# A change to a kernel

A Trainium2 kernel in raw Bass for eight cores. Each change is traced through the code before it is run; then its result is given, and at the end why.

## The inputs

From the reference program:

~~~python
kernel_name = 'mk_sandwich_d1_jaxref_4096_a152df'
def setup_inputs(seed: int = 0):
    np.random.seed(seed)
    _w = jnp.asarray
    def _L0_attn_setup():
        import jax, jax.numpy as jnp
        import numpy as np
        BH = 32
        BW = 32
        key = jax.random.key(seed)
        k1, k2, k3, k4 = jax.random.split(key, 4)
        B, S, K, N = (2, 2048, 4096, 4096)
        data = jax.random.normal(k1, (B, S, K), dtype=jnp.float32)
        weight = jax.random.normal(k2, (N, K), dtype=jnp.float32) * 0.02
        bias = jax.random.normal(k3, (N,), dtype=jnp.float32) * 0.02
        Nb, Kb = (N // BH, K // BW)
        block_on = jax.random.uniform(k4, (Nb, Kb)) < 0.3
        mask = jnp.repeat(jnp.repeat(block_on, BH, axis=0), BW, axis=1).astype(jnp.int32)
        return {'data': data, 'mask': mask, 'weight': weight, 'bias': bias}
    _L0_attn_in = _L0_attn_setup()
    def _L0_ffn_setup():
        import jax, jax.numpy as jnp
        import numpy as np
        NUM_EXPERTS = 4
        HIDDEN = 4096
        RANK = 8
        ALPHA = 8.0
        SCALE = ALPHA / RANK
        key = jax.random.key(seed)
        ks = jax.random.split(key, 6)
        B, T, H, E, R = (4, 4096, HIDDEN, NUM_EXPERTS, RANK)
        x = jax.random.normal(ks[0], (B, T, H), dtype=jnp.float32)
        W_up = jax.random.normal(ks[1], (H, H), dtype=jnp.float32) / np.sqrt(H)
        gate_w = jax.random.normal(ks[2], (E, H), dtype=jnp.float32) / np.sqrt(H)
        expert_bias = jnp.zeros((E,), dtype=jnp.float32)
        lora_A = jax.random.normal(ks[3], (E, R, H), dtype=jnp.float32) / np.sqrt(H)
        lora_B = jax.random.normal(ks[4], (E, H, R), dtype=jnp.float32) * 0.01
        return {'x': x, 'W_up': W_up, 'gate_w': gate_w, 'expert_bias': expert_bias, 'lora_A': lora_A, 'lora_B': lora_B}
    _L0_ffn_in = _L0_ffn_setup()
    _d = {
        "L0_attn_data": _L0_attn_in["data"],
        "L0_attn_mask": _L0_attn_in["mask"],
        "L0_attn_weight": _L0_attn_in["weight"],
        "L0_attn_bias": _L0_attn_in["bias"],
        "L0_ffn_W_up": _L0_ffn_in["W_up"],
        "L0_ffn_gate_w": _L0_ffn_in["gate_w"],
        "L0_ffn_expert_bias": _L0_ffn_in["expert_bias"],
        "L0_ffn_lora_A": _L0_ffn_in["lora_A"],
        "L0_ffn_lora_B": _L0_ffn_in["lora_B"],
    }
    _x0 = _d["L0_attn_data"]
    _d["L0_attn_data"] = jax.random.normal(jax.random.fold_in(jax.random.key(seed), 1), (1, 8192, 4096), dtype=_x0.dtype)
    del _x0
    return _d
~~~

## The kernel

This version passes the check below.

~~~python
import numpy as np
import ml_dtypes
from contextlib import ExitStack
import concourse.bass as bass
import concourse.mybir as mybir
from concourse.bass_utils import run_bass_kernel_spmd
F32 = mybir.dt.float32
BF16 = mybir.dt.bfloat16
I32 = mybir.dt.int32
AF = mybir.ActivationFunctionType
ALU = mybir.AluOpType
AX = mybir.AxisListType
D = 4096
T = 1024
TC = 8
KC = 32
JN = 16
NS = 256
HALF = 2048
NCORES = 8
CK = 8
CW = CK * NS
NCH = JN * KC // CK
RING = 12
HEAD = 6
FIRST = [(0, 0), (1, 0), (0, 1), (1, 1), (2, 0), (2, 1)] + [(j, i) for i in range(2, 5) for j in range(3)] + \
    [(0, 5), (1, 5), (0, 6), (2, 5), (1, 6), (0, 7), (2, 6), (1, 7), (2, 7)]
LAST = [(12, 0), (13, 0), (15, 0), (12, 1), (13, 1), (15, 1), (12, 2), (14, 0), (13, 2), (14, 1), (15, 2), (14, 2)] + \
    [(j, i) for i in range(3, 8) for j in (12, 13, 14, 15)]
XBUF = [0, 1, 2, 0, 3, 1, 4, 0, 5, 1, 2, 3, 4, 0, 5, 1]
XUSE = [XBUF[:n].count(XBUF[n]) for n in range(16)]
ATTN = [(j, i) for j in range(JN) for i in range(TC)]
FFN = FIRST + [(j, i) for j in range(3, 12) for i in range(TC)] + LAST
NB = len(ATTN)
POS = {(3, j, i): s for s, (j, i) in enumerate(ATTN)}
POS.update({(5, j, i): NB + s for s, (j, i) in enumerate(FFN)})
TILE_END = [max(POS[3 if t < JN else 5, t % JN, i] for i in range(TC)) + 1 for t in range(2 * JN)]
TILE_HEAD = [min(POS[3 if t < JN else 5, t % JN, i] for i in range(TC)) for t in range(2 * JN)]
ROW_END = [max(POS[5, j, i] for j in range(JN)) for i in range(TC)]
TR_A = [5, 7, 10, 13, 16, 19, 21, 24]
TR_B = [6, 8, 11, 14, 17, 20, 22, 25]
SQ_A = [0, 0, 0, 9, 12, 15, 18, 21]
SQ_B = [0, 0, 0, 10, 13, 16, 19, 22]
GATE = [7, 9, 12, 15, 18, 21, 23, 26]
def build_program():
    nc = bass.Bass("TRN2", target_bir_lowering=False, dynamic_dma_scratch_size=4096)
    i_x = nc.dram_tensor("x", [T, D], F32, kind="ExternalInput").ap()
    i_mw = nc.dram_tensor("mw", [NCH, 128, CW], I32, kind="ExternalInput").ap()
    i_bw = nc.dram_tensor("bw", [NCH, 128, CW], F32, kind="ExternalInput").ap()
    i_bu = nc.dram_tensor("bu", [NCH, 128, CW], F32, kind="ExternalInput").ap()
    i_ag = nc.dram_tensor("agh", [128, 32 * 36], F32, kind="ExternalInput").ap()
    i_bb = nc.dram_tensor("bb", [32, D], F32, kind="ExternalInput").ap()
    i_bias = nc.dram_tensor("bias", [1, D], F32, kind="ExternalInput").ap()
    i_eb = nc.dram_tensor("ebias", [1, 4], F32, kind="ExternalInput").ap()
    i_id = nc.dram_tensor("ident", [128, 128], BF16, kind="ExternalInput").ap()
    i_g = nc.dram_tensor("gmat", [128, 128], BF16, kind="ExternalInput").ap()
    i_tw = nc.dram_tensor("tiew", [1, 4], F32, kind="ExternalInput").ap()
    d_xmid = nc.dram_tensor("xmid", [T, D], F32, kind="Internal").ap()
    o_y = nc.dram_tensor("y", [T, D], F32, kind="ExternalOutput").ap()
    with ExitStack() as st:
        sb = lambda n, s, d: st.enter_context(nc.sbuf_tensor(n, s, d))
        psum = lambda n, s, d: st.enter_context(nc.psum_tensor(n, s, d))
        sem = lambda n: st.enter_context(nc.semaphore(n))
        fm = sb("fm", [128, KC * 1024], BF16)
        mo = sb("mo", [128, TC * 4096], BF16)
        wr = sb("wr", [128, RING * CW], BF16)
        stage = sb("stage", [128, 4 * CW], F32)
        agb = sb("agb", [128, 32 * 36], BF16)
        zfm = sb("zfm", [128, T], BF16)
        bbj = sb("bbj", [128, 4 * NS], BF16)
        identb = sb("identb", [128, 128], BF16)
        gmatb = sb("gmatb", [128, 128], BF16)
        psj = sb("psj", [128, 4 * 64], BF16)
        bm = sb("bm", [128, 4 * 64], I32)
        acc = sb("acc", [128, 2 * 128], F32)
        junk = sb("junk", [128, NS], BF16)
        bnst = sb("bnst", [128, 8 * 6], F32)
        bnmv = sb("bnmv", [128, 2 * 4], F32)
        rq1 = sb("rq1", [128, 2 * 4], F32)
        st2 = sb("st2", [128, 6 * 8], F32)
        st3 = sb("st3", [128, 8 * 6], F32)
        st4 = sb("st4", [128, 8 * 7], F32)
        hs3 = sb("hs3", [128, 8 * 4], F32)
        lg = sb("lg", [128, 4], F32)
        lgm = sb("lgm", [128, 2], F32)
        ohm = sb("ohm", [128, 8], F32)
        zpb = sb("zpb", [128, 32], BF16)
        ebias_b = sb("ebias_b", [128, 4], F32)
        tiew_b = sb("tiew_b", [128, 4], F32)
        epsv = sb("epsv", [128, 1], F32)
        warm = sb("warm", [128, 1], F32)
        pm = [psum("pm%d" % b, [128, 512], F32) for b in range(4)]
        pt = [psum("pt%d" % b, [128, 1024], BF16) for b in range(2)]
        pk = [psum("pk%d" % b, [128, 512], F32) for b in range(2)]
        d_const = [sem("d_const%d" % n) for n in range(2)]
        d_eb = [sem("d_eb%d" % n) for n in range(2)]
        d_ag = sem("d_ag")
        d_bias = sem("d_bias")
        d_bb = [sem("d_bb%d" % n) for n in range(4)]
        d_x = [sem("d_x%d" % n) for n in range(8)]
        d_mask = [sem("d_mask%d" % n) for n in range(4)]
        d_w = [sem("d_w%d" % n) for n in range(RING)]
        d_wl = sem("d_wl")
        d_xr = [sem("d_xr%d" % n) for n in range(4)]
        d_xm = [sem("d_xm%d" % n) for n in range(4)]
        d_xf = [sem("d_xf%d" % n) for n in range(6)]
        d_y = [sem("d_y%d" % n) for n in range(6)]
        v_k = sem("v_k")
        v_bn = sem("v_bn")
        v_r1 = sem("v_r1")
        v_a1 = sem("v_a1")
        v_seg = sem("v_seg")
        v_bm = sem("v_bm")
        v_wm = sem("v_wm")
        v_ev = sem("v_ev")
        v_s2 = sem("v_s2")
        v_s3 = sem("v_s3")
        v_s4 = sem("v_s4")
        v_res = sem("v_res")
        v_n3 = sem("v_n3")
        v_gate = sem("v_gate")
        v_zt = sem("v_zt")
        v_y = sem("v_y")
        a_sd1 = sem("a_sd1")
        a_n1 = sem("a_n1")
        a_tev = sem("a_tev")
        a_q = sem("a_q")
        a_sd2 = sem("a_sd2")
        a_sd3 = sem("a_sd3")
        a_sd4 = sem("a_sd4")
        a_sq3 = sem("a_sq3")
        a_ev = sem("a_ev")
        a_xc = sem("a_xc")
        t_tr = sem("t_tr")
        t_g = sem("t_g")
        t_mm = sem("t_mm")
        t_z = sem("t_z")
        t_zt = sem("t_zt")
        mof = mo[:, :].bitcast(F32)
        stagei = stage[:, :].bitcast(I32)
        stageb = stage[:, :].bitcast(BF16)
        fmf = fm[:, :].bitcast(F32)
        xin = lambda c: mof[:, (c % 4) * 4096:(c % 4 + 1) * 4096]
        xh1 = lambda c: wr[:, (8 + 2 * (c % 2)) * CW:(10 + 2 * (c % 2)) * CW]
        slot = lambda q: (wr[:, (q % RING) * CW:(q % RING + 1) * CW] if q < 2 * NCH - 4 else
                          stageb[:, (q % 4) * CW:(q % 4 + 1) * CW])
        mslot = lambda q: stagei[:, (q % 4) * CW:(q % 4 + 1) * CW]
        xhalf = lambda i, h: stage[:, (i % 2) * 4096 + h * HALF:(i % 2) * 4096 + (h + 1) * HALF]
        xfin = lambda n: (stage[:, 4096 + XBUF[n] * HALF:4096 + (XBUF[n] + 1) * HALF] if XBUF[n] < 2 else
                          fmf[:, (XBUF[n] - 2) * HALF:(XBUF[n] - 1) * HALF])
        mohalf = lambda i, h: mo[:, i * 4096 + h * HALF:i * 4096 + (h + 1) * HALF]
        moblk = lambda j, i: mo[:, i * 4096 + j * NS:i * 4096 + (j + 1) * NS]
        accs = lambda j, i: acc[:, i * 16 + j:i * 16 + j + 1]
        accq = lambda j, i: acc[:, 128 + i * 16 + j:128 + i * 16 + j + 1]
        acc_v = acc[:, :].rearrange("p (s i j) -> p s i j", s=2, j=16)
        SUM, SQ, VAR, SD, R, C = range(6)
        s2 = lambda f, i, n: st2[:, f * 8 + i:f * 8 + i + n]
        s3 = lambda f, i: st3[:, i * 6 + f:i * 6 + f + 1]
        s4 = lambda f, i: st4[:, i * 7 + f:i * 7 + f + 1]
        LN2_SET = [(0, 1), (1, 1), (2, 1), (3, 5)]
        w_cnt = lambda q: 16 * (q // RING + 1)
        bslot = lambda j: 3 if j == JN - 1 else j % 3
        def sync_prog(e):
            e.dma_start(out=identb[:, :], in_=i_id[:, :]).then_inc(d_const[0], 16)
            def load_x(c):
                for h in range(2):
                    if c >= 4:
                        e.wait_ge(a_n1 if h else v_a1, c - 3)
                    e.dma_start(out=xin(c)[:, h * HALF:(h + 1) * HALF],
                                in_=i_x[c * 128:(c + 1) * 128, h * HALF:(h + 1) * HALF]
                                ).then_inc(d_x[(c % 4) * 2 + h], 16)
            def load_mask(q):
                if q >= 4:
                    e.wait_ge(v_seg, q - 3)
                e.dma_start(out=mslot(q), in_=i_mw[q, :, :]).then_inc(d_mask[q % 4], 16)
            for c in range(4):
                load_x(c)
            e.dma_start(out=gmatb[:, :], in_=i_g[:, :]).then_inc(d_const[1], 16)
            for c in range(4, TC):
                load_mask(c - 4)
                load_x(c)
            for q in range(4, NCH):
                load_mask(q)
            for i in range(TC):
                for h in range(2):
                    s = (i % 2) * 2 + h
                    if i < 2:
                        e.wait_ge(v_seg, NCH - 3 + s)
                    else:
                        e.wait_ge(v_n3, 2 * (i - 2) + h + 1)
                        e.wait_ge(a_sq3, 2 * (i - 2) + h + 1)
                        e.wait_ge(d_xm[s], 16 * (i // 2))
                    e.dma_start(out=xhalf(i, h),
                                in_=i_x[i * 128:(i + 1) * 128, h * HALF:(h + 1) * HALF]).then_inc(d_xr[s], 16)
            for n in range(16):
                i, h = n // 2, n % 2
                e.wait_ge(v_y, n + 1)
                e.dma_start(out=o_y[i * 128:(i + 1) * 128, h * HALF:(h + 1) * HALF],
                            in_=xfin(n)).then_inc(d_y[XBUF[n]], 16)
            for b in range(6):
                e.wait_ge(d_y[b], 16 * XBUF.count(b))
            for s in range(4):
                e.wait_ge(d_xm[s], 16 * 4)
        def gpsimd_prog(e):
            def load_w(t, c):
                q = 4 * t + c
                src = i_bw if t < JN else i_bu
                if t == 2 * JN - 1:
                    if c == 0:
                        e.wait_ge(d_xm[0], 16 * 4)
                        e.wait_ge(d_xm[1], 16 * 4)
                        e.wait_ge(v_n3, 14)
                        e.wait_ge(a_sq3, 14)
                    e.dma_start(out=slot(q), in_=src[q % NCH, :, :]).then_inc(d_wl, 16)
                    return
                if t >= 3:
                    e.wait_ge(t_mm, TILE_END[t - 3])
                e.dma_start(out=slot(q), in_=src[q % NCH, :, :]).then_inc(d_w[q % RING], 16)
            def load_xmid(n):
                i, h = n // 2, n % 2
                b = XBUF[n]
                if XUSE[n] > 0:
                    e.wait_ge(d_y[b], 16 * XUSE[n])
                elif b < 2:
                    e.wait_ge(v_n3, 16)
                    e.wait_ge(a_sq3, 16)
                    e.wait_ge(d_xm[2 + b], 16 * 4)
                else:
                    e.wait_ge(t_mm, ROW_END[b - 2] + 1)
                    e.wait_ge(t_z, b - 1)
                e.wait_ge(d_xm[(i % 2) * 2 + h], 16 * (i // 2 + 1))
                e.dma_start(out=xfin(n), in_=d_xmid[i * 128:(i + 1) * 128, h * HALF:(h + 1) * HALF]
                            ).then_inc(d_xf[b], 16)
            def load_bb(j):
                if 3 <= j < JN - 1:
                    e.wait_ge(t_mm, TILE_END[JN + j - 3])
                b = bslot(j)
                e.dma_start(out=bbj[0:32, b * NS:(b + 1) * NS],
                            in_=i_bb[:, j * NS:(j + 1) * NS]).then_inc(d_bb[b], 16)
            for c in range(4):
                e.wait_ge(d_x[((c + 2) % 4) * 2 + 1], 16 * ((c + 2) // 4 + 1))
                load_w(0, c)
            e.wait_ge(d_x[5], 32)
            for c in range(2):
                load_w(1, c)
            e.wait_ge(v_a1, TC)
            e.wait_ge(a_n1, TC)
            e.dma_start(out=mo[:, 7 * 4096:8 * 4096],
                        in_=i_bias[0:1, :].broadcast_to([128, D])).then_inc(d_bias, 16)
            for c in range(2, 4):
                load_w(1, c)
            e.wait_ge(t_tr, 4 * TC)
            for c in range(4):
                load_w(2, c)
            e.dma_start(out=agb[:, :], in_=i_ag[:, :]).then_inc(d_ag, 16)
            e.wait_ge(v_k, 4)
            for j in range(3):
                load_bb(j)
            for t in list(range(3, 2 * JN - 3)) + [2 * JN - 1, 2 * JN - 3, 2 * JN - 2]:
                if t == 2 * JN - 3:
                    load_xmid(0)
                    load_xmid(1)
                for c in range(4):
                    load_w(t, c)
                if t - JN >= 3:
                    load_bb(t - JN)
            for n in range(2, 16):
                load_xmid(n)
        def tensor_prog(e):
            def transposes(n, src, groups):
                for g in groups:
                    seq = 4 * n + g
                    if seq >= 2:
                        e.wait_ge(a_tev, seq - 1)
                    for u in range(8):
                        kc = g * 8 + u
                        ins = e.transpose(pt[g % 2][:, u * 128:(u + 1) * 128],
                                          src[:, kc * 128:(kc + 1) * 128], identb[:, :])
                    ins.then_inc(t_tr, 1)
            def mask_groups(q):
                e.wait_ge(v_seg, q + 1)
                if q >= 2:
                    e.wait_ge(v_bm, q - 1)
                e.matmul(pk[q % 2][:, 0:64], gmatb[:, :], psj[:, (q % 4) * 64:(q % 4 + 1) * 64],
                         start=True, stop=True).then_inc(t_g, 1)
            def acc_chunk(bank, t, i, c, stop):
                for u in range(CK):
                    k = c * CK + u
                    ins = e.matmul(bank[:, 0:NS], fm[:, i * 4096 + k * 128:i * 4096 + (k + 1) * 128],
                                   slot(4 * t + c)[:, u * NS:(u + 1) * NS],
                                   start=(k == 0), stop=(stop and k == KC - 1))
                return ins
            def bank_free(s):
                if s >= 4:
                    if s - 4 < NB:
                        e.wait_ge(v_ev, s - 3)
                    else:
                        e.wait_ge(a_ev, 2 * (s - 4 - NB) + 2)
            def attn_block(j, i):
                s = POS[3, j, i]
                bank_free(s)
                for c in range(4):
                    if s == TILE_HEAD[j]:
                        e.wait_ge(v_wm, 4 * j + c + 1)
                    ins = acc_chunk(pm[s % 4], j, i, c, True)
                ins.then_inc(t_mm, 1)
            def head_chunk(j, c, group, at):
                e.wait_ge(v_wm, 4 * j + c + 1)
                for i in range(4):
                    if c == 0:
                        bank_free(POS[3, j, i])
                    if i == at:
                        mask_groups(group)
                    ins = acc_chunk(pm[i], j, i, c, True)
                    if c == 3:
                        ins.then_inc(t_mm, 1)
            def gates(i):
                e.wait_ge(a_tev, 32 + 4 * i + 4)
                if i >= 2:
                    e.wait_ge(v_zt, i - 1)
                for k in range(KC):
                    ins = e.matmul(pk[i % 2][:, 0:36], fm[:, i * 4096 + k * 128:i * 4096 + (k + 1) * 128],
                                   agb[:, k * 36:(k + 1) * 36], start=(k == 0), stop=(k == KC - 1))
                ins.then_inc(t_z, 1)
            def z_transpose(i):
                e.wait_ge(v_gate, 6 * i + 6)
                e.transpose(pk[i % 2][:, :].bitcast(BF16)[0:32, 512:640], zpb[:, :], identb[:, :]).then_inc(t_zt, 1)
            def ffn_block(j, i):
                s = POS[5, j, i]
                t = JN + j
                bank_free(s)
                for c in range(4):
                    if s == TILE_HEAD[t]:
                        if j == JN - 1:
                            e.wait_ge(d_wl, 16 * 4)
                        else:
                            e.wait_ge(d_w[(4 * t + c) % RING], w_cnt(4 * t + c))
                    acc_chunk(pm[s % 4], t, i, c, False)
                    if j == 0 and c == 1:
                        z_transpose(i)
                if j == 0:
                    e.wait_ge(v_zt, i + 1)
                if s == TILE_HEAD[t]:
                    e.wait_ge(d_bb[bslot(j)], 16 if j == JN - 1 else 16 * (j // 3 + 1))
                e.matmul(pm[s % 4][:, 0:NS], zfm[:, i * 128:(i + 1) * 128],
                         bbj[:, bslot(j) * NS:(bslot(j) + 1) * NS], start=False, stop=True).then_inc(t_mm, 1)
            def transposes1(c):
                e.wait_ge(v_a1, c + 1)
                transposes(c, xh1(c), (0, 1))
                e.wait_ge(a_n1, c + 1)
                transposes(c, xh1(c), (2, 3))
            e.wait_ge(d_const[0], 16)
            for c in range(4):
                transposes1(c)
            e.wait_ge(d_const[1], 16)
            e.wait_ge(a_tev, 16)
            for c in range(4):
                mask_groups(c)
                transposes1(4 + c)
                head_chunk(0, c, -1, -1)
            e.wait_ge(a_tev, 4 * TC)
            for j in range(JN):
                if 1 <= j < HEAD:
                    head_chunk(j, 0, -1, -1)
                    head_chunk(j, 1, 4 * j + 2, 0)
                    head_chunk(j, 2, 4 * j + 3, 2)
                    head_chunk(j, 3, -1, -1)
                for i in range(4 if j < HEAD else 0, TC):
                    attn_block(j, i)
                    if j < HEAD and i in (5, 6):
                        mask_groups(4 * (j + 1) + i - 5)
                    if j == HEAD - 1 and i == 7:
                        mask_groups(4 * HEAD + 2)
                        mask_groups(4 * HEAD + 3)
                    if j >= HEAD and i % 2 == 0 and j + 1 < JN:
                        mask_groups(4 * (j + 1) + i // 2)
                    if j == JN - 1:
                        for r in range(TC):
                            mid_tensor(e, r, i, transposes, gates)
            for n, (j, i) in enumerate(FFN):
                ffn_block(j, i)
                for r in range(TC):
                    mid_tensor(e, r, 8 + n, transposes, gates)
        def mid_tensor(e, r, p, transposes, gates):
            if p == TR_A[r]:
                e.wait_ge(v_n3, 2 * r + 1)
                transposes(TC + r, mo[:, r * 4096:(r + 1) * 4096], (0, 1))
            if p == TR_B[r]:
                e.wait_ge(v_n3, 2 * r + 2)
                transposes(TC + r, mo[:, r * 4096:(r + 1) * 4096], (2, 3))
            if p == GATE[r]:
                if r == 0:
                    e.wait_ge(d_ag, 16)
                    e.wait_ge(v_bm, NCH)
                gates(r)
        def vector_prog(e):
            def ln1_stats(c):
                for h in range(2):
                    e.wait_ge(d_x[(c % 4) * 2 + h], 16 * (c // 4 + 1))
                    for u in range(4):
                        n = 4 * h + u
                        e.bn_stats(bnst[:, 6 * n:6 * n + 6], xin(c)[:, n * 512:(n + 1) * 512]).then_inc(v_bn, 1)
                b = c % 4
                e.wait_ge(v_bn, 9 * c + 8)
                e.bn_aggr(bnmv[:, 2 * b:2 * b + 2], bnst[:, :]).then_inc(v_bn, 1)
            def ln1_apply(c):
                b = c % 4
                e.wait_ge(a_sd1, c + 1)
                e.reciprocal(rq1[:, 2 * b:2 * b + 1], bnmv[:, 2 * b + 1:2 * b + 2]).then_inc(v_r1, 1)
                e.wait_ge(v_r1, 2 * c + 1)
                e.scalar_tensor_tensor(rq1[:, 2 * b + 1:2 * b + 2], in0=bnmv[:, 2 * b:2 * b + 1], scalar=-1.0,
                                       in1=rq1[:, 2 * b:2 * b + 1], op0=ALU.mult, op1=ALU.mult).then_inc(v_r1, 1)
                if c >= 2:
                    e.wait_ge(t_tr, 4 * (c - 1))
                e.tensor_scalar(out=xh1(c)[:, 0:HALF], in0=xin(c)[:, 0:HALF], scalar1=bnmv[:, 2 * b:2 * b + 1],
                                scalar2=rq1[:, 2 * b:2 * b + 1], op0=ALU.subtract,
                                op1=ALU.mult).then_inc(v_a1, 1)
            def mask_sum(q):
                e.wait_ge(d_mask[q % 4], 16 * (q // 4 + 1))
                if q >= 4:
                    e.wait_ge(t_g, q - 3)
                with nc.allow_low_precision(reason="a block sum of mask ints is compared with zero"):
                    e.tensor_reduce(out=psj[:, (q % 4) * 64:(q % 4 + 1) * 64],
                                    in_=mslot(q).rearrange("p (g w) -> p g w", w=32),
                                    axis=AX.X, op=ALU.add).then_inc(v_seg, 1)
            def mask_apply(q):
                b = bm[:, (q % 4) * 64:(q % 4 + 1) * 64]
                e.wait_ge(t_g, q + 1)
                if q >= 4:
                    e.wait_ge(v_wm, q - 3)
                e.tensor_scalar(out=b, in0=pk[q % 2][:, 0:64], scalar1=0.0, scalar2=-1.0, op0=ALU.is_gt,
                                op1=ALU.mult).then_inc(v_bm, 1)
                e.wait_ge(d_w[q % RING], w_cnt(q))
                e.wait_ge(v_bm, q + 1)
                ap = slot(q).bitcast(I32).rearrange("p (g w) -> p g w", w=16)
                e.tensor_tensor(out=ap, in0=ap, in1=b.unsqueeze(2).broadcast_to([128, 64, 16]),
                                op=ALU.bitwise_and).then_inc(v_wm, 1)
            def evict(j, i):
                s = POS[3, j, i]
                e.wait_ge(t_mm, s + 1)
                e.scalar_tensor_tensor(out=moblk(j, i), in0=pm[s % 4][:, 0:NS], scalar=1.0,
                                       in1=moblk(j, 7),
                                       op0=ALU.mult, op1=ALU.add, accum_out=accs(j, i)).then_inc(v_ev, 1)
            def ln2(g):
                i, n = LN2_SET[g]
                e.wait_ge(v_ev, POS[3, JN - 1, i + n - 1] + 1)
                e.wait_ge(a_q, POS[3, JN - 1, i + n - 1] + 1)
                e.reduce_sum(st2[:, 0:16].rearrange("p (f i) -> p f i", i=8)[:, :, i:i + n],
                             acc_v[:, :, i:i + n, :], axis=AX.X).then_inc(v_s2, 1)
                e.wait_ge(v_s2, 4 * g + 1)
                e.tensor_mul(s2(VAR, i, n), s2(SUM, i, n), s2(SUM, i, n)).then_inc(v_s2, 1)
                e.wait_ge(v_s2, 4 * g + 2)
                e.scalar_tensor_tensor(s2(VAR, i, n), in0=s2(SQ, i, n), scalar=float(D), in1=s2(VAR, i, n),
                                       op0=ALU.mult, op1=ALU.subtract).then_inc(v_s2, 1)
            def ln2_r(g):
                i, n = LN2_SET[g]
                e.wait_ge(a_sd2, g + 1)
                e.reciprocal(s2(R, i, n), s2(SD, i, n)).then_inc(v_s2, 1)
            def residual(i, h):
                n = (i % 2) * 2 + h
                e.wait_ge(d_xr[n], 16 * (i // 2 + 1))
                e.wait_ge(v_s2, 4 * min(i, 3) + 4)
                e.scalar_tensor_tensor(out=xhalf(i, h), in0=mohalf(i, h), scalar=s2(R, i, 1),
                                       in1=xhalf(i, h), op0=ALU.mult, op1=ALU.add,
                                       accum_out=hs3[:, 4 * i + h:4 * i + h + 1]).then_inc(v_res, 1)
            def ln3(i):
                e.wait_ge(v_res, 2 * i + 2)
                e.wait_ge(a_sq3, 2 * i + 2)
                e.reduce_sum(st3[:, i * 6:i * 6 + 2], hs3[:, 4 * i:4 * i + 4].rearrange("p (f h) -> p f h", h=2),
                             axis=AX.X).then_inc(v_s3, 1)
                e.wait_ge(v_s3, 5 * i + 1)
                e.tensor_mul(s3(VAR, i), s3(SUM, i), s3(SUM, i)).then_inc(v_s3, 1)
                e.wait_ge(v_s3, 5 * i + 2)
                e.scalar_tensor_tensor(s3(VAR, i), in0=s3(SQ, i), scalar=float(D), in1=s3(VAR, i),
                                       op0=ALU.mult, op1=ALU.subtract).then_inc(v_s3, 1)
                e.tensor_scalar(s3(C, i), s3(SUM, i), 1.0 / D, None, ALU.mult).then_inc(v_s3, 1)
            def ln3_r(i):
                e.wait_ge(a_sd3, i + 1)
                e.reciprocal(s3(R, i), s3(SD, i)).then_inc(v_s3, 1)
            def apply3(i):
                e.wait_ge(v_s3, 5 * i + 5)
                for h in range(2):
                    e.tensor_scalar(out=mohalf(i, h), in0=xhalf(i, h), scalar1=s3(C, i),
                                    scalar2=s3(R, i), op0=ALU.subtract,
                                    op1=ALU.mult).then_inc(v_n3, 1)
            def gate(i):
                b = 6 * i
                z = pk[i % 2]
                e.wait_ge(t_z, i + 1)
                e.tensor_add(lg[:, :], z[:, 32:36], ebias_b[:, :]).then_inc(v_gate, 1)
                e.wait_ge(v_gate, b + 1)
                e.reduce_max(lgm[:, 0:1], lg[:, :], axis=AX.X).then_inc(v_gate, 1)
                e.wait_ge(v_gate, b + 2)
                e.scalar_tensor_tensor(ohm[:, 0:4], in0=lg[:, :], scalar=lgm[:, 0:1], in1=tiew_b[:, :],
                                       op0=ALU.is_ge, op1=ALU.mult).then_inc(v_gate, 1)
                e.wait_ge(v_gate, b + 3)
                e.reduce_max(lgm[:, 1:2], ohm[:, 0:4], axis=AX.X).then_inc(v_gate, 1)
                e.wait_ge(v_gate, b + 4)
                e.tensor_scalar(ohm[:, 4:8], ohm[:, 0:4], lgm[:, 1:2], None, ALU.is_equal).then_inc(v_gate, 1)
                e.wait_ge(v_gate, b + 5)
                if i >= 1:
                    e.wait_ge(t_zt, i)
                e.tensor_tensor(out=zpb[:, :].rearrange("p (x r) -> p x r", r=8),
                                in0=z[:, 0:32].rearrange("p (x r) -> p x r", r=8),
                                in1=ohm[:, 4:8].unsqueeze(2).broadcast_to([128, 4, 8]),
                                op=ALU.mult).then_inc(v_gate, 1)
            def z_copy(i):
                e.wait_ge(t_zt, i + 1)
                e.tensor_copy(out=zfm[0:32, i * 128:(i + 1) * 128],
                              in_=pk[i % 2][:, :].bitcast(BF16)[0:32, 512:640]).then_inc(v_zt, 1)
            def c2_all():
                e.wait_ge(v_s2, 16)
                e.scalar_tensor_tensor(s2(C, 0, 8), in0=s2(SUM, 0, 8), scalar=-1.0 / D, in1=s2(R, 0, 8),
                                       op0=ALU.mult, op1=ALU.mult).then_inc(v_s2, 1)
            def ln4(i):
                b = 6 * i
                e.wait_ge(a_ev, 2 * (ROW_END[i] - NB) + 2)
                e.reduce_sum(st4[:, i * 7:i * 7 + 2], acc_v[:, :, i, :], axis=AX.X).then_inc(v_s4, 1)
                e.wait_ge(v_s4, b + 1)
                e.tensor_mul(s4(VAR, i), s4(SUM, i), s4(SUM, i)).then_inc(v_s4, 1)
                e.wait_ge(v_s4, b + 2)
                e.scalar_tensor_tensor(s4(VAR, i), in0=s4(SQ, i), scalar=float(D), in1=s4(VAR, i),
                                       op0=ALU.mult, op1=ALU.subtract).then_inc(v_s4, 1)
                e.wait_ge(a_sd4, i + 1)
                e.reciprocal(s4(R, i), s4(SD, i)).then_inc(v_s4, 1)
                e.wait_ge(v_s4, b + 4)
                e.scalar_tensor_tensor(s4(C, i), in0=s4(SUM, i), scalar=-1.0 / D, in1=s4(R, i),
                                       op0=ALU.mult, op1=ALU.mult).then_inc(v_s4, 1)
                e.wait_ge(v_s4, b + 5)
                e.wait_ge(v_s2, 17)
                e.tensor_add(s4(C + 1, i), s4(C, i), s2(C, i, 1)).then_inc(v_s4, 1)
            def final(i):
                for h in range(2):
                    e.wait_ge(a_xc, 2 * i + h + 1)
                    e.scalar_tensor_tensor(out=xfin(2 * i + h), in0=mohalf(i, h), scalar=s4(R, i),
                                           in1=xfin(2 * i + h), op0=ALU.mult, op1=ALU.add).then_inc(v_y, 1)
            e.memset(epsv[:, :], 1e-5).then_inc(v_k, 1)
            e.memset(zfm[:, :], 0.0).then_inc(v_k, 1)
            e.memset(bbj[:, :], 0.0).then_inc(v_k, 1)
            e.memset(psj[:, :], 0.0).then_inc(v_k, 1)
            e.wait_ge(v_k, 4)
            for c in range(4):
                ln1_stats(c)
                ln1_apply(c)
            mask_sum(0)
            for c in range(4):
                ln1_stats(4 + c)
                if c >= 1:
                    mask_sum(c)
                ln1_apply(4 + c)
                mask_apply(c)
            e.wait_ge(d_bias, 16)
            for j in range(HEAD):
                q = 4 * j
                if j >= 1:
                    mask_sum(q + 2)
                    mask_apply(q + 2)
                    mask_sum(q + 3)
                    mask_apply(q + 3)
                for i in range(4):
                    evict(j, i)
                mask_sum(q + 4)
                evict(j, 4)
                mask_sum(q + 5)
                evict(j, 5)
                mask_apply(q + 4)
                evict(j, 6)
                mask_apply(q + 5)
                evict(j, 7)
            q = 4 * HEAD
            mask_sum(q + 2)
            mask_sum(q + 3)
            mask_apply(q + 2)
            mask_apply(q + 3)
            mask_sum(q + 4)
            for j in range(HEAD, JN - 1):
                for i in range(TC):
                    evict(j, i)
                    q = 4 * (j + 1) + (i + 1) // 2
                    if i % 2 == 0:
                        mask_apply(q)
                    elif q < NCH:
                        mask_sum(q)
            J = JN - 1
            e.wait_ge(d_eb[0], 16)
            e.wait_ge(d_eb[1], 16)
            evict(J, 0)
            ln2(0)
            ln2_r(0)
            residual(0, 0)
            evict(J, 1)
            residual(0, 1)
            evict(J, 2)
            ln2(1)
            ln2_r(1)
            ln3(0)
            ln3_r(0)
            apply3(0)
            residual(1, 0)
            ln2(2)
            evict(J, 3)
            residual(1, 1)
            ln2_r(2)
            evict(J, 4)
            ln3(1)
            ln3_r(1)
            evict(J, 5)
            apply3(1)
            evict(J, 6)
            evict(J, 7)
            gate(0)
            ln2(3)
            residual(2, 0)
            ln2_r(3)
            z_copy(0)
            residual(2, 1)
            ln3(2)
            gate(1)
            ln3_r(2)
            z_copy(1)
            apply3(2)
            residual(3, 0)
            residual(3, 1)
            ln3(3)
            ln3_r(3)
            apply3(3)
            for i in range(4, TC + 2):
                if i < TC:
                    residual(i, 0)
                    residual(i, 1)
                gate(i - 2)
                z_copy(i - 2)
                if i < TC:
                    ln3(i)
                    ln3_r(i)
                    apply3(i)
            c2_all()
            for i in range(TC):
                ln4(i)
                final(i)
        def scalar_prog(e):
            def sqrt(sm, cnt, dst, src, done):
                e.wait_ge(sm, cnt)
                e.activation(dst, src, AF.Sqrt, bias=epsv[:, 0:1], scale=1.0 / (D * D)).then_inc(done, 1)
            def tev(n, i, groups):
                for g in groups:
                    e.wait_ge(t_tr, 4 * n + g + 1)
                    e.copy(out=fm[:, i * 4096 + g * 1024:i * 4096 + (g + 1) * 1024], in_=pt[g % 2][:, :]).then_inc(a_tev, 1)
            def square(j, i):
                s = POS[3, j, i]
                e.wait_ge(v_ev, s + 1)
                if s >= 1:
                    e.wait_ge(a_q, s)
                e.activation(junk[:, :], moblk(j, i), AF.Square, accum_out=accq(j, i)).then_inc(a_q, 1)
            def sqrt2(g):
                i, n = LN2_SET[g]
                sqrt(v_s2, 4 * g + 3, s2(SD, i, n), s2(VAR, i, n), a_sd2)
            def sqrt3(i):
                sqrt(v_s3, 5 * i + 3, s3(SD, i), s3(VAR, i), a_sd3)
            def sq3(i, h):
                n = (i % 2) * 2 + h
                e.wait_ge(v_res, 2 * i + h + 1)
                e.dma_start(out=d_xmid[i * 128:(i + 1) * 128, h * HALF:(h + 1) * HALF],
                            in_=xhalf(i, h)).then_inc(d_xm[n], 16)
                e.activation(mohalf(i, h), xhalf(i, h), AF.Square,
                             accum_out=hs3[:, 4 * i + 2 + h:4 * i + 3 + h]).then_inc(a_sq3, 1)
            def ffn_evict(n):
                j, i = FFN[n]
                s = NB + n
                e.wait_ge(t_mm, s + 1)
                e.activation(out=moblk(j, i), in_=pm[s % 4][:, 0:NS], func=AF.Identity,
                             accum_out=accs(j, i)).then_inc(a_ev, 1)
                if n == 0:
                    e.wait_ge(a_q, NB)
                else:
                    e.wait_ge(a_ev, 2 * n)
                e.activation(out=junk[:, :], in_=pm[s % 4][:, 0:NS], func=AF.Square,
                             accum_out=accq(j, i)).then_inc(a_ev, 1)
            def close(i):
                sqrt(v_s4, 6 * i + 3, s4(SD, i), s4(VAR, i), a_sd4)
                e.wait_ge(v_s4, 6 * i + 6)
                for h in range(2):
                    e.wait_ge(d_xf[XBUF[2 * i + h]], 16 * (XUSE[2 * i + h] + 1))
                    e.activation(xfin(2 * i + h), xfin(2 * i + h), AF.Identity, bias=s4(C + 1, i), scale=1.0).then_inc(a_xc, 1)
            e.dma_start(out=ebias_b[:, :], in_=i_eb.broadcast_to([128, 4])).then_inc(d_eb[0], 16)
            e.dma_start(out=tiew_b[:, :], in_=i_tw.broadcast_to([128, 4])).then_inc(d_eb[1], 16)
            e.wait_ge(v_k, 1)
            e.activation(warm[:, :], epsv[:, 0:1], AF.Sqrt)
            for c in range(TC):
                b = c % 4
                e.wait_ge(v_bn, 9 * c + 9)
                e.activation(bnmv[:, 2 * b + 1:2 * b + 2], bnmv[:, 2 * b + 1:2 * b + 2], AF.Sqrt,
                             bias=epsv[:, 0:1], scale=1.0).then_inc(a_sd1, 1)
                e.wait_ge(v_r1, 2 * c + 2)
                if c >= 2:
                    e.wait_ge(t_tr, 4 * (c - 1))
                e.activation(xh1(c)[:, HALF:D], xin(c)[:, HALF:D], AF.Identity, bias=rq1[:, 2 * b + 1:2 * b + 2],
                             scale=rq1[:, 2 * b:2 * b + 1]).then_inc(a_n1, 1)
                tev(c, c, range(4))
            for j in range(JN - 1):
                for i in range(TC):
                    square(j, i)
            J = JN - 1
            square(J, 0)
            sqrt2(0)
            sq3(0, 0)
            square(J, 1)
            sq3(0, 1)
            square(J, 2)
            sqrt2(1)
            sqrt3(0)
            sq3(1, 0)
            sqrt2(2)
            square(J, 3)
            tev(TC, 0, (0, 1))
            sq3(1, 1)
            square(J, 4)
            sqrt3(1)
            tev(TC, 0, (2, 3))
            square(J, 5)
            square(J, 6)
            square(J, 7)
            sqrt2(3)
            tev(TC + 1, 1, (0, 1))
            sq3(2, 0)
            for n in range(len(FFN)):
                p = 8 + n
                ffn_evict(n)
                for i in range(1, TC):
                    if i >= 2 and p == TR_A[i]:
                        tev(TC + i, i, (0, 1))
                    if p == TR_B[i]:
                        tev(TC + i, i, (2, 3))
                if p == 8:
                    sq3(2, 1)
                    sqrt3(2)
                for i in range(3, TC):
                    if p == SQ_A[i]:
                        sq3(i, 0)
                    if p == SQ_B[i]:
                        sq3(i, 1)
                        sqrt3(i)
                for i in range(TC):
                    if NB + n == ROW_END[i]:
                        close(i)
        with nc.Block() as blk:
            blk.sync(sync_prog)
            blk.tensor(tensor_prog)
            blk.vector(vector_prog)
            blk.scalar(scalar_prog)
            blk.gpsimd(gpsimd_prog)
    return nc
def _host_layout(inputs):
    x = np.asarray(inputs["L0_attn_data"], np.float32).reshape(8192, D)
    mask = np.ascontiguousarray(np.asarray(inputs["L0_attn_mask"], np.int32).T)
    WT = np.ascontiguousarray(np.asarray(inputs["L0_attn_weight"], np.float32).T)
    WU = np.ascontiguousarray(np.asarray(inputs["L0_ffn_W_up"], np.float32).T)
    def chunks(a):
        return np.ascontiguousarray(
            a.reshape(KC // CK, CK, 128, JN, NS).transpose(3, 0, 2, 1, 4).reshape(NCH, 128, CW))
    mw = chunks(mask)
    bw = chunks(WT)
    bu = chunks(WU)
    lA = np.asarray(inputs["L0_ffn_lora_A"], np.float32).reshape(32, D)
    gw = np.asarray(inputs["L0_ffn_gate_w"], np.float32)
    AG = np.concatenate([lA, gw], axis=0)
    agh = np.ascontiguousarray(
        AG.T.reshape(KC, 128, 36).transpose(1, 0, 2).reshape(128, KC * 36))
    bb = np.ascontiguousarray(
        np.asarray(inputs["L0_ffn_lora_B"], np.float32).transpose(0, 2, 1).reshape(32, D))
    bias = np.asarray(inputs["L0_attn_bias"], np.float32).reshape(1, D)
    ebias = np.asarray(inputs["L0_ffn_expert_bias"], np.float32).reshape(1, 4)
    ident = np.eye(128, dtype=ml_dtypes.bfloat16)
    gmat = np.zeros((128, 128), dtype=ml_dtypes.bfloat16)
    for g in range(4):
        gmat[g * 32:(g + 1) * 32, g * 32:(g + 1) * 32] = 1
    tiew = np.array([[4.0, 3.0, 2.0, 1.0]], dtype=np.float32)
    shared = dict(mw=mw, bw=bw, bu=bu, agh=agh, bb=bb, bias=bias, ebias=ebias,
                  ident=ident, gmat=gmat, tiew=tiew)
    in_maps = []
    for c in range(NCORES):
        m = dict(shared)
        m["x"] = np.ascontiguousarray(x[c * T:(c + 1) * T])
        in_maps.append(m)
    return in_maps
def kernel(**inputs):
    in_maps = _host_layout(inputs)
    nc = build_program()
    res = run_bass_kernel_spmd(nc, in_maps, core_ids=list(range(NCORES)))
    out = np.concatenate([np.asarray(r["y"], np.float32) for r in res.results], axis=0)
    return np.ascontiguousarray(out.reshape(1, 8192, D))
~~~

## The check

Each version is built for the chip and then run in the instruction-level simulator with its race detector on. The run must end, and the outputs must be finite and agree with the reference within bounds. A version can fail by a data race, a semaphore race, a deadlock, NaN or inf, wrong values, a read of memory that it has not written, or a refusal by the build. The simulator fills memory that was never written with NaN and refuses most reads of bytes that still belong to an earlier tile. The race detector takes semaphore waits and drains, with what follows from them, as order. Queue order serves between TensorE's matmuls and transposes, except in the row-tile case below; on another engine it does not order a compute instruction's write after an earlier compute instruction's read, whatever the distance. It also counts as data races, when nothing orders them, two engines on one PSUM bank and 32-partition quadrant, reads included; two matmuls from different row tiles of one tiling mode into one bank and quadrant; and two Pool instructions in which different Q7 cores both read or both write the same 16 partitions, the cores being counted from each operand's start partition. A wait on an engine's compute instruction covers its earlier compute instructions. Most reads of SBUF or PSUM bytes last written under another tensor's name are refused, padding included.

## Change 1, to the kernel above

~~~diff
--- before.py
+++ after.py
@@ -65,6 +65,7 @@
         mo = sb("mo", [128, TC * 4096], BF16)
         wr = sb("wr", [128, RING * CW], BF16)
         stage = sb("stage", [128, 4 * CW], F32)
+        onesb = sb("onesb", [128, 128], BF16)
         agb = sb("agb", [128, 32 * 36], BF16)
         zfm = sb("zfm", [128, T], BF16)
         bbj = sb("bbj", [128, 4 * NS], BF16)
@@ -105,6 +106,9 @@
         d_xm = [sem("d_xm%d" % n) for n in range(4)]
         d_xf = [sem("d_xf%d" % n) for n in range(6)]
         d_y = [sem("d_y%d" % n) for n in range(6)]
+        t_bias = sem("t_bias")
+        a_bias = sem("a_bias")
+        v_bias = sem("v_bias")
         v_k = sem("v_k")
         v_bn = sem("v_bn")
         v_r1 = sem("v_r1")
@@ -142,6 +146,8 @@
         fmf = fm[:, :].bitcast(F32)
         xin = lambda c: mof[:, (c % 4) * 4096:(c % 4 + 1) * 4096]
         xh1 = lambda c: wr[:, (8 + 2 * (c % 2)) * CW:(10 + 2 * (c % 2)) * CW]
+        brow = wr[:, 4 * CW:6 * CW]
+        bwide = wr[:, 6 * CW:8 * CW]
         slot = lambda q: (wr[:, (q % RING) * CW:(q % RING + 1) * CW] if q < 2 * NCH - 4 else
                           stageb[:, (q % 4) * CW:(q % 4 + 1) * CW])
         mslot = lambda q: stagei[:, (q % 4) * CW:(q % 4 + 1) * CW]
@@ -237,16 +243,15 @@
                 b = bslot(j)
                 e.dma_start(out=bbj[0:32, b * NS:(b + 1) * NS],
                             in_=i_bb[:, j * NS:(j + 1) * NS]).then_inc(d_bb[b], 16)
+            e.dma_start(out=brow[0:1, :], in_=i_bias[0:1, :]).then_inc(d_bias, 16)
             for c in range(4):
                 e.wait_ge(d_x[((c + 2) % 4) * 2 + 1], 16 * ((c + 2) // 4 + 1))
                 load_w(0, c)
-            e.wait_ge(d_x[5], 32)
+            e.wait_ge(t_bias, 8)
+            e.wait_ge(d_x[7], 32)
             for c in range(2):
                 load_w(1, c)
-            e.wait_ge(v_a1, TC)
-            e.wait_ge(a_n1, TC)
-            e.dma_start(out=mo[:, 7 * 4096:8 * 4096],
-                        in_=i_bias[0:1, :].broadcast_to([128, D])).then_inc(d_bias, 16)
+            e.wait_ge(v_bias, 1)
             for c in range(2, 4):
                 load_w(1, c)
             e.wait_ge(t_tr, 4 * TC)
@@ -349,6 +354,13 @@
                 transposes(c, xh1(c), (0, 1))
                 e.wait_ge(a_n1, c + 1)
                 transposes(c, xh1(c), (2, 3))
+            e.wait_ge(v_k, 5)
+            e.wait_ge(d_bias, 16)
+            for b in range(8):
+                if b >= 4:
+                    e.wait_ge(a_bias, b - 3)
+                e.matmul(pm[b % 4][:, :], onesb[0:1, :], brow[0:1, b * 512:(b + 1) * 512],
+                         start=True, stop=True).then_inc(t_bias, 1)
             e.wait_ge(d_const[0], 16)
             for c in range(4):
                 transposes1(c)
@@ -357,9 +369,12 @@
             for c in range(4):
                 mask_groups(c)
                 transposes1(4 + c)
+                if c == 0:
+                    e.wait_ge(a_bias, 8)
                 head_chunk(0, c, -1, -1)
             e.wait_ge(a_tev, 4 * TC)
             for j in range(JN):
+                q = 4 * (j + 1)
                 if 1 <= j < HEAD:
                     head_chunk(j, 0, -1, -1)
                     head_chunk(j, 1, 4 * j + 2, 0)
@@ -367,13 +382,12 @@
                     head_chunk(j, 3, -1, -1)
                 for i in range(4 if j < HEAD else 0, TC):
                     attn_block(j, i)
-                    if j < HEAD and i in (5, 6):
-                        mask_groups(4 * (j + 1) + i - 5)
-                    if j == HEAD - 1 and i == 7:
-                        mask_groups(4 * HEAD + 2)
-                        mask_groups(4 * HEAD + 3)
-                    if j >= HEAD and i % 2 == 0 and j + 1 < JN:
-                        mask_groups(4 * (j + 1) + i // 2)
+                    if j < HEAD - 1 and i in (5, 6):
+                        mask_groups(q + i - 5)
+                    if j == HEAD - 1:
+                        mask_groups(q + i - 4)
+                    if j >= HEAD and i % 2 == 0 and q + 1 + i // 2 < NCH:
+                        mask_groups(q + 1 + i // 2)
                     if j == JN - 1:
                         for r in range(TC):
                             mid_tensor(e, r, i, transposes, gates)
@@ -538,7 +552,8 @@
             e.memset(zfm[:, :], 0.0).then_inc(v_k, 1)
             e.memset(bbj[:, :], 0.0).then_inc(v_k, 1)
             e.memset(psj[:, :], 0.0).then_inc(v_k, 1)
-            e.wait_ge(v_k, 4)
+            e.memset(onesb[:, :], 1.0).then_inc(v_k, 1)
+            e.wait_ge(v_k, 5)
             for c in range(4):
                 ln1_stats(c)
                 ln1_apply(c)
@@ -549,8 +564,10 @@
                     mask_sum(c)
                 ln1_apply(4 + c)
                 mask_apply(c)
-            e.wait_ge(d_bias, 16)
-            for j in range(HEAD):
+            e.wait_ge(a_n1, TC)
+            e.tensor_copy(out=mo[:, 7 * 4096:8 * 4096], in_=bwide).then_inc(v_bias, 1)
+            e.wait_ge(v_bias, 1)
+            for j in range(HEAD - 1):
                 q = 4 * j
                 if j >= 1:
                     mask_sum(q + 2)
@@ -568,19 +585,26 @@
                 mask_apply(q + 5)
                 evict(j, 7)
             q = 4 * HEAD
-            mask_sum(q + 2)
-            mask_sum(q + 3)
-            mask_apply(q + 2)
-            mask_apply(q + 3)
-            mask_sum(q + 4)
+            mask_sum(q - 2)
+            mask_apply(q - 2)
+            mask_sum(q - 1)
+            mask_apply(q - 1)
+            for i in range(4):
+                evict(HEAD - 1, i)
+            mask_sum(q)
+            for i in range(4):
+                evict(HEAD - 1, 4 + i)
+                mask_sum(q + i + 1)
+                mask_apply(q + i)
+            mask_sum(q + 5)
             for j in range(HEAD, JN - 1):
+                q = 4 * (j + 1)
                 for i in range(TC):
                     evict(j, i)
-                    q = 4 * (j + 1) + (i + 1) // 2
                     if i % 2 == 0:
-                        mask_apply(q)
-                    elif q < NCH:
-                        mask_sum(q)
+                        mask_apply(q + i // 2)
+                    elif q + 2 + i // 2 < NCH:
+                        mask_sum(q + 2 + i // 2)
             J = JN - 1
             e.wait_ge(d_eb[0], 16)
             e.wait_ge(d_eb[1], 16)
@@ -686,6 +710,9 @@
             e.dma_start(out=tiew_b[:, :], in_=i_tw.broadcast_to([128, 4])).then_inc(d_eb[1], 16)
             e.wait_ge(v_k, 1)
             e.activation(warm[:, :], epsv[:, 0:1], AF.Sqrt)
+            for b in range(8):
+                e.wait_ge(t_bias, b + 1)
+                e.copy(out=bwide[:, b * 512:(b + 1) * 512], in_=pm[b % 4][:, :]).then_inc(a_bias, 1)
             for c in range(TC):
                 b = c % 4
                 e.wait_ge(v_bn, 9 * c + 9)
~~~

### Trace

1. The diff, hunk by hunk.
- New SBUF tensor `onesb`, [128,128] bf16.
- New semaphores `t_bias`, `a_bias`, `v_bias`.
- New views `brow` (`wr` slots 4-5) and `bwide` (`wr` slots 6-7).
- GpSimd: the bias DMA goes first, as one row into `brow`. The waits before `load_w(1, c)` change to `t_bias`, `d_x[7]` and `v_bias`, and the `v_a1`/`a_n1` waits go.
- Tensor start: eight K=1 matmuls into `pm[0..3]`; `a_bias` 8 is awaited before `head_chunk(0, 0, ...)`.
- Tensor main loop: the `mask_groups` indices from j = 5 on are rewritten.
- Vector: a fifth `v_k` memset, and a copy of `bwide` into row 7 of `mo`.
- Vector: the `mask_sum`/`mask_apply` order is rewritten from tile 5 on.
- Scalar: eight copies from `pm` into `bwide`.

2. Space. Large tensors: 65536 + 65536 + 49152 + 32768 = 212992 bytes per partition. The smaller ones add 2304 + 2048 + 2048 + 256 + 256 + 512 + 1024 + 1024 + 512 = 9984, and the statistics tensors about 1152, giving 224128. `onesb` adds 256, so 224384. Against 229376 minus the 4096 scratch, 225280, there are 896 bytes left; rounding the few tiny tensors to 32 bytes costs about 128. It fits. Semaphores rise from 86 to 89, under the 256 on the core, of which some are reserved.

3. The bias matmuls. Operands are `onesb[0:1, :]` and `brow[0:1, b*512:...]`, both bf16 on partition 0. The output is [128,512] fp32, exactly one bank. `e.wait_ge(v_k, 5)` covers the memset and `e.wait_ge(d_bias, 16)` the row. The DMA casts fp32 to bf16 from GpSimd, which the Trainium skill's DMA page allows on that queue only. For b = 4, `a_bias` 1 frees `pm[0]`; for b = 7, `a_bias` 4 frees `pm[3]`. All eight use the same row tile. `head_chunk(0,0)` waits for `a_bias` 8 before reusing the banks. No PSUM conflict.

4. Can the start lock up? Scalar waits `t_bias` b+1 before its LN work, Tensor waits only for Vector memsets, GpSimd's first DMA and Scalar's copies. GpSimd's first DMA has no wait. `load_w(0, 2)` needs x chunk 4, which needs `a_n1` 1, which follows the eight copies. No cycle.

5. Reuse of `wr`. `brow` slots 4-5 are overwritten by `load_w(1, 0..1)` after `t_bias` 8, the last read. `bwide` slots 6-7 are overwritten by `load_w(1, 2..3)` after `v_bias` 1, raised by the copy that reads them. `xh1` occupies slots 8-11, so nothing overlaps. `v_bias` itself needs `mask_apply(3)`, which needs only slots 0-3, already requested. Closed.

6. The copy into row 7 of `mo`. Those bytes are the second half of `xin(7)`. The Scalar reader is covered by `e.wait_ge(a_n1, TC)`, which also covers the earlier `a_bias` copies on Scalar. The Vector `bn_stats` reads are covered by its own `v_bn` wait at 9*7 + 8 = 71. With the `v_a1` wait gone, does `evict(0, 6)` overwrite `xin(7)`'s first half unordered? It waits `t_mm` 7, and Tensor passed `v_a1` 8 in `transposes1(7)` before any `t_mm` increment. Closed.

7. `evict(j, 7)` writes the block that `evict(j, 6)` reads as bias. In tile 5 the new order places `mask_sum(q + 3)` and `mask_apply(q + 2)` between them, and that apply waits on Vector's own `v_bm`. Tiles 6-14 keep an apply at i = 6. Closed.

8. The Tensor mask sequence. Each `mask_groups` call raises `t_g` by one; nothing else raises it. Listed by hand:
- start: 0-3
- j = 0: 4, 5
- j = 1: 6, 7 in the head, then 8, 9
- j = 2: 10-13; j = 3: 14-17; j = 4: 18-21
- j = 5: head gives 22, 23; then `q` = 24 and `mask_groups(q + i - 4)` for i = 4..7 gives 24, 25, 26, 27
- j = 6: `q` = 28 and `mask_groups(q + 1 + i // 2)` for i = 0, 2, 4, 6 gives 29, 30, 31, 32

Is group 28 issued anywhere? At j = 5 the inner range starts at 4 and ends at 7, so i - 4 is at most 3. The `j >= HEAD` line does not fire for j = 5, and at j = 6 it starts at 29. Group 28 is never issued.

9. The Vector side of the same range. After tile 5's head it sums 24, then 25-28 while applying 24-27, then sums 29. In tile 6 it applies 28, 29, 30, 31 and sums 30-33. So Vector does expect group 28.

10. What happens at 28. Tensor's group 29 waits `v_seg` 30 (`mask_sum(29)`, issued) and `v_bm` 28 (apply 27, issued), so it runs and brings `t_g` from 28 to 29. `mask_apply(28)` waits `t_g` 29, passes, and reads `pk[0]`, which still holds group 26. That gives a wrong mask for chunk 28, finite. The read is not a race: group 26 is ordered before it, and group 30, the next writer of `pk[0]`, waits `v_bm` 29.

11. Does it continue past that? From here group g raises `t_g` to g rather than g + 1, so `mask_apply(q)` waits for group q + 1. Apply 29 (tile 6, i = 2) needs group 30, issued by Tensor after block (6, 2); its needs are `v_seg` 31 from `mask_sum(30)` at i = 1 and `v_bm` 29. Met. Apply 31 at i = 6 needs group 32, issued after block (6, 6), with `mask_sum(32)` at i = 5. Met. Tile 7 is the same: apply 32 at i = 0 needs group 33, whose sum ran at tile 6, i = 7. `mask_sum(q)`'s wait `t_g` q - 3 is only stricter, so `psj` has no race. The pattern holds through the middle tiles.

12. The last trip. At j = 14, `q` = 60: groups 61, 62, 63 go out for i = 0, 2, 4; for i = 6, 60 + 1 + 3 = 64 is not below `NCH` = 64. At j = 15 none. Total increments of `t_g`: 64 - 1 = 63. On Vector, `mask_apply(62)` at i = 4 waits `t_g` 63 and passes. `mask_apply(63)` at i = 6 executes `e.wait_ge(t_g, q + 1)` with 64. No increment remains, so Vector stops there for ever.

13. The rest follows. `v_wm` stays at 63, and Tensor at tile 15, chunk 3 waits `v_wm` 64. Scalar's `square` waits on `v_ev`, and Sync's stores on `v_y`. Nothing can release `t_g`.

14. Weighing. The bias rebuild is ordered and legal. The missing group 28 first corrupts one weight chunk silently, but no output is ever stored, because the short `t_g` count blocks Vector at chunk 63 on every schedule. The forecast is a deadlock.

Verdict before the run: it deadlocks (chance of passing: 2 in 100).

### Result

The version deadlocked.

~~~text
DeadlockException: Deadlock detected!
simulate(): machine quiescent with 5 timeline(s) still parked — deadlock:
  Core 0: DVE is stuck at I-11073 (EventSemaphore, just before kernel.py:445): t_g (Sem185) is 63 and must be >= 64. Everything found on this core that adds to it has run; PE I-4720 (Matmult, kernel.py:289) is the last in program order.
  Core 0: PL is stuck at I-12903 (EventSemaphore, just before kernel.py:224): t_mm (Sem186) is 120 and must be >= 128. PE I-4856 (Matmult, kernel.py:294) would add 1, but comes 8 instructions after I-4848, where PE is stuck; 135 more instructions would add to it.
  Core 0: SP is stuck at I-204 (EventSemaphore, just before kernel.py:199): v_n3 (Sem170) is 0 and must be >= 1. DVE I-11124 (TensorScalarPtr, kernel.py:497) would add 1, but comes 51 instructions after I-11073, where DVE is stuck; 15 more instructions would add to it.
  Core 0: ACT is stuck at I-12024 (EventSemaphore, just before kernel.py:678): v_ev (Sem165) is 119 and must be >= 120. DVE I-11080 (TensorScalarPtr, kernel.py:455) would add 1, but comes 7 instructions after I-11073, where DVE is stuck; 8 more instructions would add to it.
  Core 0: PE is stuck at I-4848 (EventSemaphore, just before kernel.py:294): v_wm (Sem164) is 63 and must be >= 64. DVE I-11078 (TensorTensor, kernel.py:450) would add 1, but comes 5 instructions after I-11073, where DVE is stuck.
~~~

## Trying a fix

Steps 8, 12 and 13 found this. The message agrees: `t_g` ends at 63 below 64, with DVE parked in `mask_apply(63)` and PE waiting for `v_wm` 64. The repair must issue group 28 between groups 27 and 29, after block (5, 7), when `mask_sum(28)` can run.

~~~diff
--- before.py
+++ after.py
@@ -387,4 +387,6 @@
                     if j == HEAD - 1:
                         mask_groups(q + i - 4)
+                        if i == 7:
+                            mask_groups(q + 4)
                     if j >= HEAD and i % 2 == 0 and q + 1 + i // 2 < NCH:
                         mask_groups(q + 1 + i // 2)
~~~

`t_g` now reaches 64, and each group again matches its apply. Group 28 needs `v_seg` 29, whose sum follows `evict(5, 7)`, and `v_bm` 27 from apply 26, which frees `pk[0]`; neither needs tile 6, so no cycle forms. The bias rows already ran in the first try. What remains is a race in tile 15 or later that the stop hid, but that code is unchanged and its counts are whole again. Chance of passing: 91 in 100.

The patched version passed the check.

The run confirms that issuing group 28 cures the fault and that `t_g` reaches 64; the patched version was not run on a chip. The patch adds one order: chunks 0 to 2 of block (6, 0) now also come after `evict(5, 7)` and `mask_sum(28)`. Issuing it in tile 6, before group 29, would also serve.

## Why change 1 failed

The rule comes from the code: a wait for 64 cannot be met by 63 increments, and a count tells how many groups have run, not which. The passing kernel was protected by `mask_groups(4 * (j + 1) + i // 2)`, whose first call at j = 6, i = 0 follows on from the four groups issued for the tile before. A chip executing this program would hang too (not run).

The trace in hindsight. The trace's forecast of a deadlock was right. Steps 8 and 12 decided it and hold. Sync does not get as far as the stores that step 13 names: the message has SP parked earlier, at the load of x that waits for `v_n3`.

Vector's progress to tile 14 bears out step 11: the late-by-one pattern does not stop earlier. The wrong mask of step 10 was never compared; the patched version does not have it, since group 28 is issued there. That version's pass agrees with the bias rebuild being sound in the simulator, as steps 2 to 6 held.

To carry over. When a producer loop and a consumer loop are re-indexed to run one item ahead, list every item on both sides across the hand-over between the two loop forms, and compare the total increments with the last wait.
